# A change to a kernel

A Trainium2 kernel in raw Bass. Each change is traced through the code before it is run; then its result is given, and at the end why.

## The inputs

From the reference program:

~~~python
kernel_name = 'mk_hybrid_d2_jaxref_r8_187ce4'
~~~

The reference program's inputs, by name, type and shape:

~~~text
L0_attn_a_X: float32 [4, 512, 128]
L0_attn_a_Wq: float32 [128, 1024]
L0_attn_a_Wk: float32 [128, 256]
L0_attn_a_Wv: float32 [128, 256]
L0_attn_a_Wpost: float32 [1024, 128]
L0_attn_b_Wq: float32 [128, 256]
L0_attn_b_Wk: float32 [128, 256]
L0_attn_b_Wv: float32 [128, 128]
L0_attn_b_Wo: float32 [128, 128]
L0_attn_b_lambda_q1: float32 [8]
L0_attn_b_lambda_k1: float32 [8]
L0_attn_b_lambda_q2: float32 [8]
L0_attn_b_lambda_k2: float32 [8]
L0_attn_b_gamma: float32 [128]
L0_attn_b_beta: float32 [128]
L0_ffn_W_r: float32 [128, 128]
L0_ffn_W_k: float32 [128, 128]
L0_ffn_W_v: float32 [128, 128]
L0_ffn_mu_r: float32 [128]
L0_ffn_mu_k: float32 [128]
L1_attn_a_cpe1_w: float32 [128, 1, 3]
L1_attn_a_cpe1_b: float32 [128]
L1_attn_a_norm1_g: float32 [128]
L1_attn_a_norm1_b: float32 [128]
L1_attn_a_in_w: float32 [128, 128]
L1_attn_a_in_b: float32 [128]
L1_attn_a_actp_w: float32 [128, 128]
L1_attn_a_actp_b: float32 [128]
L1_attn_a_dwc_w: float32 [128, 1, 3]
L1_attn_a_dwc_b: float32 [128]
L1_attn_a_qk_w: float32 [128, 256]
L1_attn_a_qk_b: float32 [256]
L1_attn_a_lepe_w: float32 [128, 1, 3]
L1_attn_a_lepe_b: float32 [128]
L1_attn_a_out_w: float32 [128, 128]
L1_attn_a_out_b: float32 [128]
L1_attn_a_cpe2_w: float32 [128, 1, 3]
L1_attn_a_cpe2_b: float32 [128]
L1_attn_a_norm2_g: float32 [128]
L1_attn_a_norm2_b: float32 [128]
L1_attn_a_fc1_w: float32 [128, 512]
L1_attn_a_fc1_b: float32 [512]
L1_attn_a_fc2_w: float32 [512, 128]
L1_attn_a_fc2_b: float32 [128]
L1_attn_b_wq_w: float32 [128, 128]
L1_attn_b_wq_b: float32 [128]
L1_attn_b_wk_w: float32 [128, 128]
L1_attn_b_wk_b: float32 [128]
L1_attn_b_wv_w: float32 [128, 128]
L1_attn_b_wv_b: float32 [128]
L1_attn_b_wo_w: float32 [128, 128]
L1_attn_b_wo_b: float32 [128]
L1_ffn_w_router: float32 [128, 8]
L1_ffn_w_gating: float32 [128, 8]
L1_ffn_w_gate: float32 [8, 128, 512]
L1_ffn_w_up: float32 [8, 128, 512]
L1_ffn_w_down: float32 [8, 512, 128]
~~~

## The kernel

This version passes the check below. Parts that the changes do not touch are left out, as marked.

~~~python
from contextlib import ExitStack
import numpy as np
import concourse.bass as bass
from concourse import mybir
P = 128
C = 128
B = 4
T = 512
N = B * T
NT = N // P
TPC = T // P
HH = 4
D8 = 8
DA = 64
NE = 8
FF = 512
FB = FF // P
UNITS = HH * TPC
LEAD_A = 3
LEAD_N = 8
RECIP_AT, PROJECT_AT, ADD_AT, TURN_AT = 10, 5, 9, 12
SPLIT8 = 3
ROWS8 = SPLIT8 * SPLIT8 * D8
SHIFT8 = 96
NSH = 2 * HH
EPS = 1e-5
F32 = mybir.dt.float32
BF16 = mybir.dt.bfloat16
ALU = mybir.AluOpType
ACT = mybir.ActivationFunctionType
AX = mybir.AxisListType
W_COLS = [
# ... lines 33 to 39 left out
K_COLS = [("ident", 128), ("mean", 128), ("rope", 128), ("ropeT", 128), ("block", 128), ("pick", 6)]
V_COLS = [
# ... lines 42 to 47 left out
LAMBDA_INIT = 0.8 - 0.6 * float(np.exp(-0.3 * 11))
def offsets(cols):
    at, out = 0, {}
    for name, n in cols:
        out[name] = (at, n)
        at += n
    return out, at
def few(g, n):
    return isinstance(g, int) and g < n
def run_groups(eng, ng, body, head=2, tail=2):
    loops = (ng - head - tail) // 3
    for g in range(head):
        body(g, g % 3, g // 3)
    with eng.Fori(0, loops) as t:
        for q in range(head, head + 3):
            body(3 * t + q, q % 3, t + q // 3)
    for g in range(3 * loops + head, ng):
        body(g, g % 3, g // 3)
def build(nc, x_in, wts, cst, vec, moe_w, stack_const, ident_bf, out):
    wofs, wn = offsets(W_COLS)
    kofs, kn = offsets(K_COLS)
    with ExitStack() as ctx:
        def sb(name, shape, dt=F32):
            return ctx.enter_context(nc.sbuf_tensor(name, shape, dt))
        sems = {}
        def sem(name):
            if name not in sems:
                sems[name] = ctx.enter_context(nc.semaphore(name))
            return sems[name]
        def dram(name, shape, dt):
            return nc.dram_tensor(name, shape, dt, kind="Internal").ap()
        a_q = dram("a_q", (16, 2, DA, HH, T), BF16)
        a_k = dram("a_k", (16, 2, DA, T), BF16)
        a_v = dram("a_v", (16, P, TPC, DA), F32)
        n_q = dram("n_q", (32, SPLIT8, D8, HH, T), BF16)
        n_k = dram("n_k", (32, SPLIT8, D8, HH, T), BF16)
# ... lines 84 to 87 left out
        u_buf = sb("u_buf", [P, 2 * N])
        sq = sb("sq", [P, N])
        std = sb("std", [P, N])
        pbuf = sb("pbuf", [P, 8, T])
        parts_out = sb("parts_out", [P, 4, SPLIT8, T], BF16)
        arena = sb("arena", [P, 6 * N])
        wsb = sb("wsb", [P, wn])
        ksb = sb("ksb", [P, kn])
        vsb = sb("vsb", [P, len(V_COLS)])
        moe = sb("moe", [P, 3, NE, FF])
        identb = sb("identb", [P, P], BF16)
        wog = xn[:, 0:6 * P].rearrange("p (m n) -> p m n", m=3)
        osum = sq[:, 0:2 * T].rearrange("p (s t) -> p s t", s=2)
        osum3 = sq[:, 0:3 * T].rearrange("p (s t) -> p s t", s=3)
        n_inv = std[:, 2 * T:3 * T]
        onorm = std[:, 0:2 * T].rearrange("p (s t) -> p s t", s=2)
        maskrow = sq[:, N // 2:N].bitcast(BF16)
        mx = sb("mx", [P, UNITS])
        shift = sb("shift", [P, TPC, 2, HH], BF16)
        small = sb("small", [P, 64])
        dev = sb("dev", [P, NT])
        rdev = sb("rdev", [P, NT])
        rsum = sb("rsum", [P, UNITS])[:, :]
        ps = ctx.enter_context(nc.psum_tensor("ps", [P, 8, T], F32))
        def w(name, a=0, n=None):
            o, full = wofs[name]
            return wsb[:, o + a:o + a + (full - a if n is None else n)]
        def k(name):
            o, n = kofs[name]
            return ksb[:, o:o + n]
        def v(name):
            i = V_COLS.index(name)
            return vsb[:, i:i + 1]
        def ch(t, c):
            return t[:, c * T:(c + 1) * T]
        def bf_view(at, n):
            return arena[:, at:at + n // 2].bitcast(BF16)
        st_a = [bf_view(1024 * i, 2048).rearrange("p (h t) -> p h t", h=HH) for i in range(3)]
        st_b = [bf_view(3072 + 1024 * i, 2048).rearrange("p (h t) -> p h t", h=HH) for i in range(3)]
# ... lines 127 to 141 left out
        tscore = [ps[:, 2 + i, :] for i in range(2)]
        o_bank = [ps[:, 4 + i, :] for i in range(2)]
        sh_bank, pr_bank = ps[:, 6, :], ps[:, 7, :]
        n_score = [ps[:, i, :] for i in range(3)]
        n_tscore = [ps[:, 3 + i, :] for i in range(3)]
# ... lines 147 to 149 left out
        def link(dve, ins):
            dchain[0] += 1
            ins.then_inc(sem("dve_chain"), 1)
            dve.wait_ge(sem("dve_chain"), dchain[0])
        def stage_end(eng, s):
            eng.drain().then_inc(sem("stage_done"), 1)
            eng.wait_ge(sem("stage_done"), 5 * s)
        def ln_pe(pe, i, src, src_ready=None):
# ... lines 158 to 161 left out
            for c in range(B):
                pe.wait_ge(sem("ln_sq"), B * i + c + 1)
                for j in range(TPC):
                    last = nc.tensor.matmul(bankB[c][:, j:j + 1], sq[:, c * T + j * P:c * T + (j + 1) * P],
                                            k("mean")[:, 0:1], start=True, stop=True)
                last.then_inc(sem("ln_var"), 1)
# ... lines 168 to 174 left out
        def ln_act(act, i, dst):
            for c in range(B):
                act.wait_ge(sem("ln_cent"), B * i + c + 1)
                nc.scalar.activation(ch(sq, c), ch(dst, c), ACT.Square).then_inc(sem("ln_sq"), 1)
            for c in range(B):
                act.wait_ge(sem("ln_var"), B * i + c + 1)
                nc.scalar.activation(dev[:, TPC * c:TPC * (c + 1)], bankB[c][:, 0:TPC], ACT.Sqrt, bias=v("eps")) \
                    .then_inc(sem("ln_std"), 1)
# ... lines 183 to 197 left out
        def conv_dve(dve, dst, src, c, center, left, right, bias):
            d, s = ch(dst, c), ch(src, c)
            link(dve, nc.vector.tensor_scalar(d, s, v(center), v(bias), ALU.mult, ALU.add))
            link(dve, nc.vector.scalar_tensor_tensor(d[:, 1:T], s[:, 0:T - 1], v(left), d[:, 1:T], ALU.mult, ALU.add))
            return nc.vector.scalar_tensor_tensor(d[:, 0:T - 1], s[:, 1:T], v(right), d[:, 0:T - 1],
                                                  ALU.mult, ALU.add)
        x_tok = sq[:, :].rearrange("p (t c) -> p t c", t=NT)
        def load_sp(sp):
            sp.dma_start(x_tok, x_in.rearrange("b (t p) c -> p (b t) c", p=P)).then_inc(sem("x_loaded"), 16)
            sp.dma_start(ksb[:, :], cst).then_inc(sem("const_loaded"), 16)
            sp.dma_start(vsb[:, :], vec).then_inc(sem("const_loaded"), 16)
            sp.dma_start(identb[:, :], ident_bf).then_inc(sem("const_loaded"), 16)
            sp.dma_start(wsb[:, :], wts).then_inc(sem("weights_loaded"), 16)
            sp.dma_start(moe[:, :, :, :], moe_w).then_inc(sem("moe_loaded"), 16)
            sp.wait_ge(sem("x_loaded"), 16)
            sp.wait_ge(sem("const_loaded"), 48)
        def load_pe(pe):
            pe.wait_ge(sem("x_loaded"), 16)
            pe.wait_ge(sem("const_loaded"), 48)
            for t in range(NT):
                nc.tensor.transpose(ps[:, t // TPC, (t % TPC) * P:(t % TPC + 1) * P], x_tok[:, t, :],
                                    k("ident")).then_inc(sem("x_turned"), 1)
        def load_act(act):
            for c in range(B):
                act.wait_ge(sem("x_turned"), TPC * (c + 1))
                nc.scalar.activation(ch(x, c), bankA[c], ACT.Copy).then_inc(sem("x_set"), 1)
        NQA, NKA = 8, 2
        NPA = NQA + NKA
        def aproj_pe(pe):
# ... lines 227 to 238 left out
            for t in range(NT):
# ... lines 240 to 242 left out
                else:
                    pe.wait_ge(sem("a_vset"), t - 7)
                nc.tensor.matmul(ps[:, n % 8, 0:HH * DA], xn[:, t * P:(t + 1) * P], w("a_wv"), start=True,
                                 stop=True).then_inc(sem("a_vproj"), 1)
        def aproj_act(act):
            ln_act(act, 0, xn)
            for n in range(NPA * B):
                act.wait_ge(sem("a_proj"), n + 1)
                if n >= 4:
                    act.wait_ge(sem(f"a_put{n % 4}"), 16 * (n // 4))
                    act.wait_ge(sem("a_lo"), n - 3)
                nc.scalar.activation(parts_out[:, n % 4, 0, :], ps[:, n % 8, :], ACT.Copy).then_inc(sem("a_hi"), 1)
            for t in range(NT):
                act.wait_ge(sem("a_vproj"), t + 1)
                nc.scalar.activation(v_wide[:, t, :], ps[:, (NPA * B + t) % 8, 0:HH * DA],
                                     ACT.Copy).then_inc(sem("a_vset"), 1)
        def aproj_dve(dve):
            ln_dve(dve, 0, x, xn)
            for n in range(NPA * B):
                dve.wait_ge(sem("a_hi"), n + 1)
                if n >= 4:
                    dve.wait_ge(sem(f"pool_put{n % 4}"), 16 * (n // 4))
                nc.vector.tensor_tensor(parts_out[:, n % 4, 1, :], ps[:, n % 8, :], parts_out[:, n % 4, 0, :],
                                        ALU.subtract).then_inc(sem("a_lo"), 1)
        def a_store(eng, part, ready, put):
            for n in range(NPA * B):
                b, j = n // NPA, n % NPA
                eng.wait_ge(sem(ready), n + 1)
                if j < NQA:
                    dst = a_q[HH * b + j // 2, part, :, 2 * (j % 2):2 * (j % 2) + 2, :].rearrange("d h t -> h d t")
                else:
                    g = HH * b + 2 * (j - NQA)
                    dst = a_k[g:g + 2, part, :, :]
                eng.dma_start(dst, parts_out[:, n % 4, part, :]).then_inc(sem(f"{put}{n % 4}"), 16)
        def aproj_sp(sp):
            a_store(sp, 0, "a_hi", "a_put")
            for t in range(NT):
                sp.wait_ge(sem("a_vset"), t + 1)
                b, i = t // TPC, t % TPC
                sp.dma_start(a_v[HH * b:HH * b + HH, :, i, :].rearrange("g p d -> p g d"),
                             v_wide[:, t, :].rearrange("p (g d) -> p g d", g=HH)).then_inc(sem("a_vput"), 16)
            for i in range(4):
                sp.wait_ge(sem(f"a_put{i}"), 16 * NPA * B // 4)
            sp.wait_ge(sem("a_vput"), 16 * NT)
        def aproj_pool(pool):
            for c in range(B):
                pool.wait_ge(sem("ln_out"), c + 1)
                nc.gpsimd.tensor_tensor(ch(x, c), ch(x, c), ch(xn, c), ALU.add).then_inc(sem("x_plus_n"), 1)
            a_store(pool, 1, "a_lo", "pool_put")
            for i in range(4):
                pool.wait_ge(sem(f"pool_put{i}"), 16 * NPA * B // 4)
        NGA = 16
        def aload(sp, g, m):
            s = sem(f"a_got{m}")
            sp.dma_start(st_a[m], a_q[bass.ds(g, 1), 0].rearrange("g d h t -> g d (h t)").broadcast_to([2, DA, HH * T])).then_inc(s, 16)
            sp.dma_start(st_b[m][0:DA], a_q[bass.ds(g, 1), 1].rearrange("g d h t -> (g d) h t")).then_inc(s, 16)
            sp.dma_start(ka[m], a_k[bass.ds(g, 1)].rearrange("g a d t -> (g a d) t")).then_inc(s, 16)
            sp.dma_start(st_c[m][0:DA], a_k[bass.ds(g, 1), 0].rearrange("g d t -> d g t")
                         .broadcast_to([DA, HH, T])).then_inc(s, 16)
            sp.dma_start(va[m][:, :, DA:2 * DA], a_v[bass.ds(g, 1)].rearrange("g p k d -> (g p) k d")).then_inc(s, 16)
        def a_sp(sp):
            for m in range(3):
                sp.dma_start(st_c[m][DA:DA + NSH], stack_const[24:24 + NSH].rearrange("p (h t) -> p h t", h=HH)) \
                    .then_inc(sem("a_sel"), 16)
            aload(sp, 0, 0)
            aload(sp, 1, 1)
            def body(g, m, o):
                if isinstance(g, int) and g + 2 >= NGA:
                    return
                if not (isinstance(g, int) and g == 0):
                    sp.wait_ge(sem("a_av"), UNITS * g)
                aload(sp, g + 2, (m + 2) % 3)
            run_groups(sp, NGA, body)
            sp.wait_ge(sem("a_sel"), 48)
        def a_pe(pe):
            def pass1(m, u, slot):
                h, i = u // TPC, u % TPC
                q = slice(i * P, (i + 1) * P)
                nc.tensor.matmul(score[slot], st_a[m][:, h, q], ka[m], start=True, stop=False)
                nc.tensor.matmul(score[slot], st_b[m][0:DA, h, q], st_c[m][0:DA, h, :], start=False,
                                 stop=True).then_inc(sem("a_s"), 1)
            def values(g, m, u, first):
                h, i = u // TPC, u % TPC
                pe.wait_ge(sem("a_exp"), UNITS * g + u + 1)
                if i == 0 and not (first and h < 2):
                    pe.wait_ge(sem("a_oset"), HH * g + h - 1)
                o = DA if h % 2 == 0 else 0
                nc.tensor.matmul(o_bank[h % 2], va[m][:, i, o:o + P], pbuf[:, u % 4, :], start=(i == 0),
                                 stop=(i == TPC - 1)).then_inc(sem("a_av"), 1)
            def turn_sums(g, pair):
                pe.wait_ge(sem("a_oset"), HH * g + 2 * pair + 2)
                for i in range(TPC):
                    for j in range(2):
                        last = nc.tensor.matmul(sh_bank[:, 2 * i + j:2 * i + j + 1], osum[:, j, i * P:(i + 1) * P],
                                                k("pick")[:, HH + j:HH + j + 1], start=True, stop=True)
                last.then_inc(sem("a_sums"), 1)
            def spread(g, pair):
                pe.wait_ge(sem("a_rec"), 2 * g + pair + 1)
                for i in range(TPC):
                    for j in range(2):
                        last = nc.tensor.matmul(sh_bank[DA * j:DA * j + DA, i * P:(i + 1) * P],
                                                rsum[:, 2 * i + j:2 * i + j + 1].broadcast_to([P, DA]), k("ident"),
                                                start=True, stop=True)
                last.then_inc(sem("a_spread"), 1)
            def project(g, m, pair, first):
                if pair == 0:
                    pe.wait_ge(sem("a_wset"), g + 1)
                    if not first:
                        pe.wait_ge(sem("a_add"), g)
                pe.wait_ge(sem("a_norm"), HH * g + 2 * pair + 2)
                nc.tensor.matmul(pr_bank, wog[:, m, pair * P:(pair + 1) * P], onorm[:, pair, :],
                                 start=(pair == 0), stop=(pair == 1)).then_inc(sem("a_pr"), 1)
            def turn_shift(g):
                pe.wait_ge(sem("a_shift"), g + 1)
                for i in range(TPC):
                    last = nc.tensor.matmul(sh_bank[0:NSH, i * P:(i + 1) * P], shift[:, i, :, :], identb[:, :],
                                            start=True, stop=True)
                last.then_inc(sem("a_turn"), 1)
            pe.wait_ge(sem("a_got0"), 80)
            for u in range(UNITS + LEAD_A):
                if u >= 2:
                    pe.wait_ge(sem("a_max"), u - 1)
                if u == UNITS:
                    turn_shift(0)
                    pe.wait_ge(sem("a_got1"), 80)
                pass1(u // UNITS, u % UNITS, u % 2)
            def body(g, m, o):
                first = isinstance(g, int) and g == 0
                if first:
                    pe.wait_ge(sem("a_sel"), 48)
                    pe.wait_ge(sem("a_ones"), 1)
                for u in range(UNITS):
                    h, i = u // TPC, u % TPC
                    ahead, u1 = 1 + (u + LEAD_A) // UNITS, (u + LEAD_A) % UNITS
                    if not (isinstance(g, int) and g + ahead >= NGA):
                        if u1 == 0:
                            pe.wait_ge(sem(f"a_got{(m + 2) % 3}"), 80 * (o + (m + 2) // 3 + 1))
                        pe.wait_ge(sem("a_max"), UNITS * (g + ahead) + u1 - 1)
                        pass1((m + ahead) % 3, u1, u1 % 2)
                    if i == 0:
                        pe.wait_ge(sem("a_shset"), HH * g + h + 1)
                    if not (first and u < 2):
                        pe.wait_ge(sem("a_exp"), UNITS * g + u - 1)
                    q = slice(i * P, (i + 1) * P)
                    nc.tensor.matmul(tscore[u % 2], ka[m][:, q], st_a[m][:, h, :], start=True, stop=False)
                    nc.tensor.matmul(tscore[u % 2], st_c[m][0:DA + NSH, h, q], st_b[m][0:DA + NSH, h, :],
                                     start=False, stop=True).then_inc(sem("a_t"), 1)
                    if u >= 1:
                        values(g, m, u - 1, first)
                    elif not first:
                        values(g - 1, (m + 2) % 3, UNITS - 1, False)
                    if not first and u == 3:
                        pe.wait_ge(sem("a_shset"), HH * g + HH)
                        turn_sums(g - 1, 1)
                    if not first and u == 5:
                        spread(g - 1, 1)
                    if not first and u == 7:
                        project(g - 1, (m + 2) % 3, 1, first)
                    if u == 11:
                        if first:
                            pe.wait_ge(sem("a_shset"), HH)
                        turn_sums(g, 0)
                    if u == 13:
                        spread(g, 0)
                    if u == 15:
                        project(g, m, 0, first)
                        if not (isinstance(g, int) and g == NGA - 1):
                            turn_shift(g + 1)
            run_groups(pe, NGA, body)
            values(NGA - 1, (NGA - 1) % 3, UNITS - 1, False)
            turn_sums(NGA - 1, 1)
            spread(NGA - 1, 1)
            project(NGA - 1, (NGA - 1) % 3, 1, False)
        def a_act(act):
            def shifts(g, m):
                act.wait_ge(sem("a_turn"), g + 1)
                for h in range(HH):
                    nc.scalar.activation(st_b[m][DA:DA + NSH, h, :], sh_bank[0:NSH, :], ACT.Copy) \
                        .then_inc(sem("a_shset"), 1)
            shifts(0, 0)
            def copy_out(g, h, first):
                act.wait_ge(sem("a_av"), UNITS * g + TPC * h + TPC)
                if not (first and h < 2):
                    act.wait_ge(sem("a_norm"), HH * g + h - 1)
                nc.scalar.activation(osum[:, h % 2, :], o_bank[h % 2], ACT.Copy).then_inc(sem("a_oset"), 1)
            def body(g, m, o):
                first = isinstance(g, int) and g == 0
                for u in range(UNITS):
                    act.wait_ge(sem("a_t"), UNITS * g + u + 1)
                    if not (first and u < 4):
                        act.wait_ge(sem("a_av"), UNITS * g + u - 3)
                    nc.scalar.activation(pbuf[:, u % 4, :], tscore[u % 2], ACT.Exp, scale=DA ** -0.5) \
                        .then_inc(sem("a_exp"), 1)
                    if u == 1 and not first:
                        copy_out(g - 1, 3, False)
                    if u == 7:
                        copy_out(g, 0, first)
                    if u == 9:
                        copy_out(g, 1, first)
                    if u == 14:
                        copy_out(g, 2, first)
                if not (isinstance(g, int) and g == NGA - 1):
                    shifts(g + 1, (m + 1) % 3)
            run_groups(act, NGA, body)
            copy_out(NGA - 1, 3, False)
        def a_dve(dve):
            def row_max(n, u):
                dve.wait_ge(sem("a_s"), n)
                h, i = u // TPC, u % TPC
                nc.vector.reduce_max(mx[:, i * HH + h:i * HH + h + 1], score[u % 2], AX.X).then_inc(sem("a_max"), 1)
            def negate(n, g):
                dve.wait_ge(sem("a_max"), n)
                m3 = mx[:, :].rearrange("p (i h) -> p i h", i=TPC)
                nc.vector.tensor_scalar(shift[:, :, 0, :], m3, -1.0, None, ALU.mult).then_inc(sem("a_shift_hi"), 1)
                dve.wait_ge(sem("a_shift_hi"), g + 1)
                nc.vector.scalar_tensor_tensor(shift[:, :, 1, :], m3, -1.0, shift[:, :, 0, :], ALU.mult,
                                               ALU.subtract).then_inc(sem("a_shift"), 1)
                dve.wait_ge(sem("a_shift"), g + 1)
            def add(g):
                dve.wait_ge(sem("a_pr"), 2 * g + 2)
                at = (g // HH) * T
                nc.vector.tensor_tensor(x[:, bass.ds(at, T)], x[:, bass.ds(at, T)], pr_bank, ALU.add) \
                    .then_inc(sem("a_add"), 1)
            def recip(g, pair):
                dve.wait_ge(sem("a_sums"), 2 * g + pair + 1)
                nc.vector.reciprocal(rsum[:, 0:2 * TPC], sh_bank[:, 0:2 * TPC]).then_inc(sem("a_rec"), 1)
            def norm(g, pair, first):
                dve.wait_ge(sem("a_spread"), 2 * g + pair + 1)
                if not first:
                    dve.wait_ge(sem("a_pr"), 2 * g + pair - 1)
                for j in range(2):
                    r = slice(DA * j, DA * j + DA)
                    nc.vector.tensor_tensor(onorm[r, pair, :], osum[r, j, :], sh_bank[r, :], ALU.mult) \
                        .then_inc(sem("a_norm"), 1)
            for u in range(UNITS + LEAD_A):
                if u == UNITS:
                    negate(UNITS, 0)
                row_max(u + 1, u % UNITS)
            def body(g, m, o):
                first = isinstance(g, int) and g == 0
                for u in range(UNITS):
                    ahead, u1 = 1 + (u + LEAD_A) // UNITS, (u + LEAD_A) % UNITS
                    if not (isinstance(g, int) and g + ahead >= NGA):
                        row_max(UNITS * (g + ahead) + u1 + 1, u1)
                        if u1 == UNITS - 1:
                            negate(UNITS * (g + 2), g + 1)
                    if not first and u == 4:
                        recip(g - 1, 1)
                    if not first and u == 6:
                        norm(g - 1, 1, isinstance(g, int) and g == 1)
                    if not first and u == 8:
                        add(g - 1)
                    if u == 12:
                        recip(g, 0)
                    if u == 14:
                        norm(g, 0, first)
            run_groups(dve, NGA, body)
            recip(NGA - 1, 1)
            norm(NGA - 1, 1, False)
            add(NGA - 1)
        def a_pool(pool):
            for m in range(3):
                nc.gpsimd.memset(va[m][:, :, 0:DA], 1.0)
                last = nc.gpsimd.memset(va[m][:, :, 2 * DA:3 * DA], 1.0)
            last.then_inc(sem("a_ones"), 1)
            def body(g, m, o):
                if not (isinstance(g, int) and g < 3):
                    pool.wait_ge(sem("a_pr"), 2 * g - 4)
                kv = g % HH
                nc.gpsimd.tensor_copy(wog[:, m, :], wsb[:, bass.ds(kv * (2 * P) + wofs["a_wpost"][0], 2 * P)]) \
                    .then_inc(sem("a_wset"), 1)
            run_groups(pool, NGA, body, 3, 0)
        class Narrow:
            def __init__(self, n, ln, tensors, groups_per_batch, heads, bias, masked, before):
                self.n, self.ln, self.tensors, self.gpb = n, ln, tensors, groups_per_batch
                self.heads, self.bias, self.masked = heads, bias, masked
                self.ng = B * groups_per_batch
                self.before = before
                self.pool_base = 4 * NPA * B if before is None else before.pool_base + 4 * before.np
                self.np = 2 * tensors * B
            def s(self, name):
                return sem(f"n_{name}")
            def base(self, name):
                if self.before is None:
                    return 0
                e = self.before
                if name[:3] == "got":
                    return 96 * len(range(int(name[3]), e.ng, 3))
                if name[:3] == "put":
                    return 32 * (e.np // 4)
                once = {"mask": 1, "maskput": 16, "rows": 96, "ones": 1, "vproj": NT, "vset": NT}
                if name in once:
                    return once[name]
                if name in ("proj", "full", "rest", "mid", "hi", "lo"):
                    return e.np
                return e.ng * {"s": UNITS, "max": UNITS, "t": UNITS, "exp": UNITS, "shset": HH, "av": TPC,
                               "gath": 16, "recput": 16, "recgot": 16}.get(name, 1)
            def proj(self, idx):
                b, j = idx // (2 * self.tensors), idx % (2 * self.tensors)
                kind, tj = ("q", j) if j < self.tensors else ("k", j - self.tensors)
                return b, kind, tj
            def proj_pe(self, pe):
                ln_pe(pe, self.ln, x)
# ... lines 546 to 559 left out
            def proj_act(self, act):
                ln_act(act, self.ln, xn)
                def middle(idx):
                    act.wait_ge(self.s("rest"), self.base("rest") + idx + 1)
                    nc.scalar.activation(parts_out[:, idx % 4, 1, :], ch(pb[1], idx % 4), ACT.Copy) \
                        .then_inc(self.s("mid"), 1)
                for idx in range(self.np):
# ... lines 567 to 653 left out
            def load(self, sp, g, m):
# ... lines 655 to 659 left out
                sp.dma_start(st_c[m][0:ROWS8], n_k[bass.ds(g, 1)].rearrange("g a i h t -> g (a i) (h t)")
                             .broadcast_to([3, 24, HH * T])).then_inc(s, 16)
                b = g // self.gpb
                sp.dma_start(st_c[m][ROWS8:ROWS8 + 1], n_mask[bass.ds(b, 1)].unsqueeze(1).broadcast_to([1, HH, T])) \
                    .then_inc(s, 16)
                sp.dma_start(st_c[m][ROWS8 + 1:ROWS8 + 2], n_mask[bass.ds(b, 1)].unsqueeze(1)
                             .broadcast_to([1, HH, T])).then_inc(s, 16)
            def invert(self, sp, g, m):
                sp.wait_ge(self.s("oset"), self.base("oset") + g + 1)
                sp.dma_start(rsum, osum3[D8:P:32, m, :]) \
                    .then_inc(self.s("gath"), 16)
                sp.wait_ge(self.s("rec"), self.base("rec") + g + 1)
                sp.dma_start(n_rec.rearrange("j (c k) -> (j c) k", k=UNITS), rsum).then_inc(self.s("recput"), 16)
                sp.wait_ge(self.s("recput"), self.base("recput") + 16 * (g + 1))
                sp.dma_start(n_inv, n_rec.unsqueeze(1).broadcast_to([HH, P // HH, T])).then_inc(self.s("recgot"), 16)
            def main_sp(self, sp):
                self.load(sp, 0, 0)
                self.load(sp, 1, 1)
                def body(g, m, o):
                    if not (isinstance(g, int) and g + 2 >= self.ng):
                        if not few(g, 1):
                            sp.wait_ge(self.s("t"), self.base("t") + UNITS * g)
                        self.load(sp, g + 2, (m + 2) % 3)
                    if not few(g, 1):
                        self.invert(sp, g - 1, (m + 2) % 3)
                run_groups(sp, self.ng, body)
                self.invert(sp, self.ng - 1, (self.ng - 1) % 3)
            def main_pe(self, pe):
                def pass1(m, u):
                    i, h = u // HH, u % HH
                    nc.tensor.matmul(n_score[(m + u) % 3], st_a[m][0:ROWS8 + 2, h, i * P:(i + 1) * P],
                                     st_c[m][0:ROWS8 + 2, h, :], start=True, stop=True).then_inc(self.s("s"), 1)
                def values(g, m, i, first):
                    pe.wait_ge(self.s("exp"), self.base("exp") + UNITS * g + HH * (i + 1))
                    if i == 0:
                        pe.wait_ge(self.s("vst"), self.base("vst") + g + 1)
                        if not first:
                            pe.wait_ge(self.s("oset"), self.base("oset") + g)
                    for h in range(HH):
                        last = nc.tensor.matmul(n_o[32 * h:32 * h + 32, :], vn[m][:, i, h, :],
                                                pbuf[:, HH * (i % 2) + h, :], start=(i == 0), stop=(i == TPC - 1))
                    last.then_inc(self.s("av"), 1)
                def project(g, m):
                    pe.wait_ge(self.s("norm"), self.base("norm") + g + 1)
                    nc.tensor.matmul(n_x, wog[:, m, 0:P], onorm[:, 0, :], start=True, stop=True) \
                        .then_inc(self.s("pr"), 1)
                def turn_shift(g):
                    pe.wait_ge(self.s("shift"), self.base("shift") + g + 1)
                    for i in range(TPC):
                        last = nc.tensor.matmul(n_x[0:NSH, i * P:(i + 1) * P], shift[:, i, :, :], identb[:, :],
                                                start=True, stop=True)
                    last.then_inc(self.s("turn"), 1)
# ... lines 712 to 719 left out
                def body(g, m, o):
                    first = isinstance(g, int) and g == 0
                    for u in range(UNITS):
                        i, h = u // HH, u % HH
                        ahead, u1 = 1 + (u + LEAD_N) // UNITS, (u + LEAD_N) % UNITS
                        if not (isinstance(g, int) and g + ahead >= self.ng):
                            if u1 == 0:
                                got = f"got{(m + 2) % 3}"
                                pe.wait_ge(self.s(got), self.base(got) + 96 * (o + (m + 2) // 3 + 1))
                            pe.wait_ge(self.s("max"), self.base("max") + UNITS * (g + ahead) + u1 - 2)
                            pass1((m + ahead) % 3, u1)
                        if i == 0:
                            pe.wait_ge(self.s("shset"), self.base("shset") + HH * g + h + 1)
                        if not (first and u < 3):
                            pe.wait_ge(self.s("exp"), self.base("exp") + UNITS * g + u - 2)
                        nc.tensor.matmul(n_tscore[(m + u) % 3], st_c[m][0:SHIFT8 + NSH, h, i * P:(i + 1) * P],
                                         st_a[m][0:SHIFT8 + NSH, h, :], start=True, stop=True).then_inc(self.s("t"), 1)
                        if u == 2 and not first:
                            values(g - 1, (m + 2) % 3, TPC - 1, False)
                        if h == 3 and i >= 1:
                            values(g, m, i - 1, first)
                        if u == PROJECT_AT and not few(g, 2):
                            project(g - 2, (m + 1) % 3)
                        if u == TURN_AT and not (isinstance(g, int) and g == self.ng - 1):
                            if not few(g, 2):
                                pe.wait_ge(self.s("add"), self.base("add") + g - 1)
                            turn_shift(g + 1)
# ... lines 747 to 752 left out
            def main_act(self, act):
                def shift_row(g, m, h):
                    act.wait_ge(self.s("turn"), self.base("turn") + g + 1)
                    nc.scalar.activation(st_a[m][SHIFT8:SHIFT8 + NSH, h, :], n_x[0:NSH, :], ACT.Copy) \
                        .then_inc(self.s("shset"), 1)
                for h in range(HH):
                    shift_row(0, 0, h)
                def copy_out(g, m):
                    act.wait_ge(self.s("av"), self.base("av") + TPC * g + TPC)
                    if not few(g, 3):
                        act.wait_ge(self.s("norm"), self.base("norm") + g - 2)
                    nc.scalar.activation(osum3[:, m, :], n_o, ACT.Copy).then_inc(self.s("oset"), 1)
                def body(g, m, o):
                    first = isinstance(g, int) and g == 0
                    for u in range(UNITS):
                        act.wait_ge(self.s("t"), self.base("t") + UNITS * g + u + 1)
                        if u % HH == 0 and not (first and u < 2 * HH):
                            act.wait_ge(self.s("av"), self.base("av") + TPC * g + u // HH - 1)
                        nc.scalar.activation(pbuf[:, u % 8, :], n_tscore[(m + u) % 3], ACT.Exp, scale=D8 ** -0.5) \
                            .then_inc(self.s("exp"), 1)
                        if u == 4 and not first:
                            copy_out(g - 1, (m + 2) % 3)
                        if u in (TURN_AT + 1, TURN_AT + 2) and not (isinstance(g, int) and g == self.ng - 1):
                            for h in (0, 1) if u == TURN_AT + 1 else (2, 3):
                                shift_row(g + 1, (m + 1) % 3, h)
                run_groups(act, self.ng, body, 4)
                copy_out(self.ng - 1, (self.ng - 1) % 3)
            def main_dve(self, dve):
                def row_max(n, m, u):
                    dve.wait_ge(self.s("s"), self.base("s") + n)
                    nc.vector.reduce_max(mx[:, u:u + 1], n_score[(m + u) % 3], AX.X).then_inc(self.s("max"), 1)
                def negate(n, g):
                    dve.wait_ge(self.s("max"), self.base("max") + n)
                    m3 = mx[:, :].rearrange("p (i h) -> p i h", i=TPC)
                    nc.vector.tensor_scalar(shift[:, :, 0, :], m3, -1.0, None, ALU.mult).then_inc(self.s("shift_hi"), 1)
                    dve.wait_ge(self.s("shift_hi"), self.base("shift_hi") + g + 1)
                    nc.vector.scalar_tensor_tensor(shift[:, :, 1, :], m3, -1.0, shift[:, :, 0, :], ALU.mult,
                                                   ALU.subtract).then_inc(self.s("shift"), 1)
                    dve.wait_ge(self.s("shift"), self.base("shift") + g + 1)
                def recip(g):
                    if not few(g, 1):
                        dve.wait_ge(self.s("norm"), self.base("norm") + g)
                    dve.wait_ge(self.s("gath"), self.base("gath") + 16 * (g + 1))
                    nc.vector.reciprocal(rsum, rsum).then_inc(self.s("rec"), 1)
                def add(g):
                    dve.wait_ge(self.s("pr"), self.base("pr") + g + 1)
                    at = (g // self.gpb) * T
                    dst = x if self.masked else acc_narrow
                    nc.vector.tensor_tensor(dst[:, bass.ds(at, T)], dst[:, bass.ds(at, T)], n_x, ALU.add) \
                        .then_inc(self.s("add"), 1)
# ... lines 803 to 806 left out
                def body(g, m, o):
                    first = isinstance(g, int) and g == 0
                    for u in range(UNITS):
                        ahead, u1 = 1 + (u + LEAD_N) // UNITS, (u + LEAD_N) % UNITS
                        if not (isinstance(g, int) and g + ahead >= self.ng):
                            row_max(UNITS * (g + ahead) + u1 + 1, (m + ahead) % 3, u1)
                            if u1 == UNITS - 1:
                                negate(UNITS * (g + 2), g + 1)
                        if u == RECIP_AT and not first:
                            recip(g - 1)
                        if u == ADD_AT and not few(g, 2):
                            add(g - 2)
# ... lines 819 to 822 left out
            def main_pool(self, pool):
                def norm(g, m, first):
                    pool.wait_ge(self.s("recgot"), self.base("recgot") + 16 * (g + 1))
                    if not first:
                        pool.wait_ge(self.s("pr"), self.base("pr") + g)
                    nc.gpsimd.tensor_tensor(onorm[:, 0, :], osum3[:, m, :], n_inv, ALU.mult) \
                        .then_inc(self.s("norm"), 1)
                def operands(g, m):
                    b = g // self.gpb
# ... lines 832 to 848 left out
                def body(g, m, o):
                    if not few(g, 2):
                        norm(g - 2, (m + 1) % 3, few(g, 3))
                    if not (isinstance(g, int) and g == self.ng - 1):
                        if not few(g, 2):
                            pool.wait_ge(self.s("pr"), self.base("pr") + g - 1)
                        operands(g + 1, (m + 1) % 3)
# ... lines 856 to 860 left out
        def bnorm_dve(dve):
            ln_dve(dve, 3, acc_narrow, pb[0], "b_gamma", "b_beta")
            for c in range(B):
                dve.wait_ge(sem("ln_out"), B * 3 + c + 1)
                nc.vector.tensor_tensor(ch(x, c), ch(x, c), ch(pb[0], c), ALU.add).then_inc(sem("bnorm_add"), 1)
        def mix_pe(pe, r, i):
            ln_pe(pe, i, x)
            for c in range(B):
                pe.wait_ge(sem("mix_r_in"), B * r + c + 1)
                nc.tensor.matmul(bankA[c], w("f_wr"), ch(tmp[0], c), start=True, stop=True).then_inc(sem("mix_r"), 1)
                pe.wait_ge(sem("mix_k_in"), B * r + c + 1)
                nc.tensor.matmul(bankB[c], w("f_wk"), ch(tmp[1], c), start=True, stop=True).then_inc(sem("mix_k"), 1)
            for c in range(B):
                pe.wait_ge(sem("mix_sq"), B * r + c + 1)
                nc.tensor.matmul(bankB[c], w("f_wv"), ch(tmp[3], c), start=True, stop=True).then_inc(sem("mix_v"), 1)
        def mix_act(act, r, i):
            ln_act(act, i, xn)
            for c in range(B):
                act.wait_ge(sem("mix_r"), B * r + c + 1)
                nc.scalar.activation(ch(tmp[2], c), bankA[c], ACT.Sigmoid).then_inc(sem("mix_sig"), 1)
                act.wait_ge(sem("mix_k"), B * r + c + 1)
                nc.scalar.activation(ch(tmp[3], c), bankB[c], ACT.Relu).then_inc(sem("mix_relu"), 1)
                act.wait_ge(sem("mix_relu"), B * r + c + 1)
                nc.scalar.activation(ch(tmp[3], c), ch(tmp[3], c), ACT.Square).then_inc(sem("mix_sq"), 1)
# ... lines 885 to 901 left out
        EQ, EK = ub
        KF = pb[0]
        TOK = pb[1]
        KT = [parts_out[:, 2 * j:2 * j + 2, :, :].rearrange("p a b t -> p (a b t)").bitcast(F32)[:, 0:T]
# ... lines 906 to 909 left out
        def sub(t, c):
            return t[:, c * P:(c + 1) * P]
# ... lines 912 to 952 left out
            def fc2(n):
                c, f = n // FB, n % FB
                pe.wait_ge(sem("l_gelu"), n + 1)
                nc.tensor.matmul(bankB[c], w("m_fc2", f * P, P), pbuf[:, n % 8, :], start=(f == 0),
                                 stop=(f == FB - 1)).then_inc(sem("l_fc2"), 1)
# ... lines 958 to 969 left out
        def lin_act(act):
# ... lines 971 to 986 left out
            for c in range(B):
                act.wait_ge(sem("l_kt"), c + 1)
                if c >= 2:
                    act.wait_ge(sem("l_kv"), c - 1)
                nc.scalar.activation(KT[c % 2], bankB[c], ACT.Copy).then_inc(sem("l_ktset"), 1)
                act.wait_ge(sem("l_vt"), c + 1)
                nc.scalar.activation(ch(TOK, c), bankB[c], ACT.Copy).then_inc(sem("l_vtset"), 1)
            for c in range(B):
                act.wait_ge(sem("l_den"), c + 1)
# ... lines 996 to 1066 left out
        NU = NE * FB
# ... lines 1068 to 1078 left out
                def weights(e):
                    if e == 0:
                        pe.wait_ge(sem("e_cwc"), cc + 1)
                    else:
                        pe.wait_ge(sem("e_xs"), cc * NE + e)
                    for j in range(TPC):
                        last = nc.tensor.matmul(w_bank[:, j * P:(j + 1) * P],
                                                cwc[:, j * NE + e:j * NE + e + 1].broadcast_to([P, P]), k("ident"),
                                                start=True, stop=True)
                    last.then_inc(sem("e_w"), 1)
                def down(n):
                    e, f = n // FB, n % FB
                    pe.wait_ge(sem("e_hid"), cc * NU + n + 1)
                    nc.tensor.matmul(y_bank, moe[:, 2, e, f * P:(f + 1) * P], hid[n % 4], start=(n == 0),
                                     stop=(n == NU - 1)).then_inc(sem("e_down"), 1)
# ... lines 1094 to 1122 left out
        def moe_dve(dve, r, i):
# ... lines 1124 to 1136 left out
            link(dve, nc.vector.reciprocal(red[:, 0:NT], red[:, 0:NT]))
            nc.vector.tensor_tensor(cw3, cw3, red[:, 0:NT].unsqueeze(2).broadcast_to([P, NT, NE]), ALU.mult).then_inc(sem("e_cw"), 1)
            dve.wait_ge(sem("e_cw"), r + 1)
            with dve.Fori(0, B) as c:
# ... lines 1141 to 1143 left out
                def scaled(e):
                    dve.wait_ge(sem("e_w"), cc * NE + e + 1)
                    nc.vector.tensor_tensor(xs[e % 2], xn[:, at], w_bank, ALU.mult).then_inc(sem("e_xs"), 1)
# ... lines 1147 to 1159 left out
        def out_pe(pe):
            for t in range(NT):
                nc.tensor.transpose(ps[:, t // TPC, (t % TPC) * P:(t % TPC + 1) * P], x[:, t * P:(t + 1) * P],
                                    k("ident")).then_inc(sem("y_turned"), 1)
        def out_act(act):
            for c in range(B):
                act.wait_ge(sem("y_turned"), TPC * (c + 1))
                nc.scalar.activation(ch(sq, c), bankA[c], ACT.Copy).then_inc(sem("y_set"), 1)
        def out_sp(sp):
            for c in range(B):
                sp.wait_ge(sem("y_set"), c + 1)
                sp.dma_start(out[c].rearrange("(t p) c -> p t c", p=P),
                             ch(sq, c).rearrange("p (t c) -> p t c", t=TPC)).then_inc(sem("y_out"), 16)
            sp.wait_ge(sem("y_out"), 16 * B)
        @block.sync
# ... lines 1175 to 1320 left out
    pick = (rows[:, None] == np.array([D8, 32 + D8, 64 + D8, 96 + D8, DA, 0])).astype(np.float32)
# ... lines 1322 to 1328 left out
def kernel(**inputs):
# ... lines 1330 to 1334 left out
    def narrow(wt, tensors):
        return wt.reshape(C, tensors, 4, HH, D8).transpose(0, 1, 2, 4, 3).reshape(C, -1)
    def narrow_vec(b):
        return b.reshape(4, HH, D8).transpose(0, 2, 1).reshape(-1)
    def out_rows(wt, groups, per_head):
        o = np.zeros((P, groups, C), np.float32)
        for g in range(groups):
            for j in range(HH):
                hd = (HH * g + j) // per_head
                o[32 * j:32 * j + D8, g] = wt[hd * D8:(hd + 1) * D8]
        return o.reshape(P, -1)
# ... lines 1346 to 1385 left out
    aps = [nc.dram_tensor(n, t.shape, mybir.dt.from_np(t.dtype), kind="ExternalInput").ap() for n, t in arrays.items()]
    out = nc.dram_tensor("out", (B, T, C), F32, kind="ExternalOutput").ap()
# ... lines 1388 to 1391 left out
~~~

## The check

Each version is built for the chip and then run in the instruction-level simulator with its race detector on. The run must end, and the outputs must be finite and agree with the reference within bounds. A version can fail by a data race, a semaphore race, a deadlock, NaN or inf, wrong values, a read of memory that it has not written, or a refusal by the build. The simulator fills memory that was never written with NaN and refuses most reads of bytes that still belong to an earlier tile.

## Change 1, to the kernel above

~~~diff
--- before.py
+++ after.py
@@ -99,7 +99,9 @@
         wog = xn[:, 0:6 * P].rearrange("p (m n) -> p m n", m=3)
         osum = sq[:, 0:2 * T].rearrange("p (s t) -> p s t", s=2)
         osum3 = sq[:, 0:3 * T].rearrange("p (s t) -> p s t", s=3)
+        osum4 = sq[:, :].rearrange("p (s t) -> p s t", s=HH)
         n_inv = std[:, 2 * T:3 * T]
+        inv = std[:, 2 * T:4 * T].rearrange("p (s t) -> p s t", s=2)
         onorm = std[:, 0:2 * T].rearrange("p (s t) -> p s t", s=2)
         maskrow = sq[:, N // 2:N].bitcast(BF16)
         mx = sb("mx", [P, UNITS])
@@ -306,13 +308,20 @@
                     .then_inc(sem("a_sel"), 16)
             aload(sp, 0, 0)
             aload(sp, 1, 1)
+            def swap_sums(g, pair):
+                sp.wait_ge(sem("a_oset"), HH * g + 2 * pair + 2)
+                sp.dma_start(inv[0:DA, pair, :], osum4[DA:2 * DA, 2 * pair, :]).then_inc(sem("a_swap"), 16)
+                sp.dma_start(inv[DA:2 * DA, pair, :], osum4[0:DA, 2 * pair + 1, :]).then_inc(sem("a_swap"), 16)
             def body(g, m, o):
-                if isinstance(g, int) and g + 2 >= NGA:
-                    return
-                if not (isinstance(g, int) and g == 0):
-                    sp.wait_ge(sem("a_av"), UNITS * g)
-                aload(sp, g + 2, (m + 2) % 3)
+                if not (isinstance(g, int) and g + 2 >= NGA):
+                    if not few(g, 1):
+                        sp.wait_ge(sem("a_av"), UNITS * g)
+                    aload(sp, g + 2, (m + 2) % 3)
+                if not few(g, 1):
+                    swap_sums(g - 1, 1)
+                swap_sums(g, 0)
             run_groups(sp, NGA, body)
+            swap_sums(NGA - 1, 1)
             sp.wait_ge(sem("a_sel"), 48)
         def a_pe(pe):
             def pass1(m, u, slot):
@@ -329,21 +338,6 @@
                 o = DA if h % 2 == 0 else 0
                 nc.tensor.matmul(o_bank[h % 2], va[m][:, i, o:o + P], pbuf[:, u % 4, :], start=(i == 0),
                                  stop=(i == TPC - 1)).then_inc(sem("a_av"), 1)
-            def turn_sums(g, pair):
-                pe.wait_ge(sem("a_oset"), HH * g + 2 * pair + 2)
-                for i in range(TPC):
-                    for j in range(2):
-                        last = nc.tensor.matmul(sh_bank[:, 2 * i + j:2 * i + j + 1], osum[:, j, i * P:(i + 1) * P],
-                                                k("pick")[:, HH + j:HH + j + 1], start=True, stop=True)
-                last.then_inc(sem("a_sums"), 1)
-            def spread(g, pair):
-                pe.wait_ge(sem("a_rec"), 2 * g + pair + 1)
-                for i in range(TPC):
-                    for j in range(2):
-                        last = nc.tensor.matmul(sh_bank[DA * j:DA * j + DA, i * P:(i + 1) * P],
-                                                rsum[:, 2 * i + j:2 * i + j + 1].broadcast_to([P, DA]), k("ident"),
-                                                start=True, stop=True)
-                last.then_inc(sem("a_spread"), 1)
             def project(g, m, pair, first):
                 if pair == 0:
                     pe.wait_ge(sem("a_wset"), g + 1)
@@ -391,27 +385,15 @@
                         values(g, m, u - 1, first)
                     elif not first:
                         values(g - 1, (m + 2) % 3, UNITS - 1, False)
-                    if not first and u == 3:
-                        pe.wait_ge(sem("a_shset"), HH * g + HH)
-                        turn_sums(g - 1, 1)
-                    if not first and u == 5:
-                        spread(g - 1, 1)
-                    if not first and u == 7:
-                        project(g - 1, (m + 2) % 3, 1, first)
-                    if u == 11:
-                        if first:
-                            pe.wait_ge(sem("a_shset"), HH)
-                        turn_sums(g, 0)
-                    if u == 13:
-                        spread(g, 0)
-                    if u == 15:
-                        project(g, m, 0, first)
-                        if not (isinstance(g, int) and g == NGA - 1):
-                            turn_shift(g + 1)
+                    if u == 4 and not first:
+                        project(g - 1, (m + 2) % 3, 0, few(g, 2))
+                    if u == 12 and not first:
+                        project(g - 1, (m + 2) % 3, 1, False)
+                    if u == 15 and not (isinstance(g, int) and g == NGA - 1):
+                        turn_shift(g + 1)
             run_groups(pe, NGA, body)
             values(NGA - 1, (NGA - 1) % 3, UNITS - 1, False)
-            turn_sums(NGA - 1, 1)
-            spread(NGA - 1, 1)
+            project(NGA - 1, (NGA - 1) % 3, 0, False)
             project(NGA - 1, (NGA - 1) % 3, 1, False)
         def a_act(act):
             def shifts(g, m):
@@ -422,9 +404,9 @@
             shifts(0, 0)
             def copy_out(g, h, first):
                 act.wait_ge(sem("a_av"), UNITS * g + TPC * h + TPC)
-                if not (first and h < 2):
-                    act.wait_ge(sem("a_norm"), HH * g + h - 1)
-                nc.scalar.activation(osum[:, h % 2, :], o_bank[h % 2], ACT.Copy).then_inc(sem("a_oset"), 1)
+                if not first:
+                    act.wait_ge(sem("a_norm"), HH * g + h - 3)
+                nc.scalar.activation(osum4[:, h, :], o_bank[h % 2], ACT.Copy).then_inc(sem("a_oset"), 1)
             def body(g, m, o):
                 first = isinstance(g, int) and g == 0
                 for u in range(UNITS):
@@ -434,7 +416,7 @@
                     nc.scalar.activation(pbuf[:, u % 4, :], tscore[u % 2], ACT.Exp, scale=DA ** -0.5) \
                         .then_inc(sem("a_exp"), 1)
                     if u == 1 and not first:
-                        copy_out(g - 1, 3, False)
+                        copy_out(g - 1, 3, few(g, 2))
                     if u == 7:
                         copy_out(g, 0, first)
                     if u == 9:
@@ -463,17 +445,17 @@
                 at = (g // HH) * T
                 nc.vector.tensor_tensor(x[:, bass.ds(at, T)], x[:, bass.ds(at, T)], pr_bank, ALU.add) \
                     .then_inc(sem("a_add"), 1)
-            def recip(g, pair):
-                dve.wait_ge(sem("a_sums"), 2 * g + pair + 1)
-                nc.vector.reciprocal(rsum[:, 0:2 * TPC], sh_bank[:, 0:2 * TPC]).then_inc(sem("a_rec"), 1)
-            def norm(g, pair, first):
-                dve.wait_ge(sem("a_spread"), 2 * g + pair + 1)
+            def recip(g, pair, i):
+                dve.wait_ge(sem("a_swap"), 32 * (2 * g + pair + 1))
+                q = slice(i * P, (i + 1) * P)
+                nc.vector.reciprocal(inv[:, pair, q], inv[:, pair, q]).then_inc(sem("a_rec"), 1)
+            def norm(g, pair, j, first):
                 if not first:
                     dve.wait_ge(sem("a_pr"), 2 * g + pair - 1)
-                for j in range(2):
-                    r = slice(DA * j, DA * j + DA)
-                    nc.vector.tensor_tensor(onorm[r, pair, :], osum[r, j, :], sh_bank[r, :], ALU.mult) \
-                        .then_inc(sem("a_norm"), 1)
+                dve.wait_ge(sem("a_rec"), TPC * (2 * g + pair + 1))
+                r = slice(DA * j, DA * j + DA)
+                nc.vector.tensor_tensor(onorm[r, pair, :], osum4[r, 2 * pair + j, :], inv[r, pair, :], ALU.mult) \
+                    .then_inc(sem("a_norm"), 1)
             for u in range(UNITS + LEAD_A):
                 if u == UNITS:
                     negate(UNITS, 0)
@@ -486,19 +468,23 @@
                         row_max(UNITS * (g + ahead) + u1 + 1, u1)
                         if u1 == UNITS - 1:
                             negate(UNITS * (g + 2), g + 1)
-                    if not first and u == 4:
-                        recip(g - 1, 1)
-                    if not first and u == 6:
-                        norm(g - 1, 1, isinstance(g, int) and g == 1)
-                    if not first and u == 8:
+                    if u in (0, 1) and not first:
+                        norm(g - 1, 0, u, few(g, 2))
+                    if 4 <= u < 8 and not first:
+                        recip(g - 1, 1, u - 4)
+                    if u in (8, 9) and not first:
+                        norm(g - 1, 1, u - 8, few(g, 2))
+                    if 11 <= u < 15:
+                        recip(g, 0, u - 11)
+                    if u == 15 and not first:
                         add(g - 1)
-                    if u == 12:
-                        recip(g, 0)
-                    if u == 14:
-                        norm(g, 0, first)
             run_groups(dve, NGA, body)
-            recip(NGA - 1, 1)
-            norm(NGA - 1, 1, False)
+            for j in range(2):
+                norm(NGA - 1, 0, j, False)
+            for i in range(TPC):
+                recip(NGA - 1, 1, i)
+            for j in range(2):
+                norm(NGA - 1, 1, j, False)
             add(NGA - 1)
         def a_pool(pool):
             for m in range(3):
~~~

### Trace

1. The hunks in order.
- Views: `osum4` is all of `sq` (4 x 512 columns) and `inv` is `std[:, 1024:2048]`.
- `a_sp`: adds `swap_sums` (two DMAs on `a_swap`) and removes the early return.
- `a_pe`: removes `turn_sums` and `spread`, and with them `a_sums`, `a_spread` and their use of `sh_bank`. `project` moves to u=4 and u=12 of the next group.
- `a_act`: `copy_out` writes `osum4[:, h]` and waits on `a_norm` at `HH*g+h-3`.
- `a_dve`: `recip` runs in four quarters on `inv`, `norm` is split by j, and `add` moves to u=15.

2. Shapes and memory. `sq` and `std` are [128, 2048] fp32, so `osum4` slots are 0:512 up to 1536:2048, and `inv` ends at 2048 while `onorm` ends at 1024. `maskrow` overlaps slots 2 and 3, and its writer is in unprinted narrow code. No printed attention line uses it, and `stage_end` separates stages. No allocation is added.

3. Are the right sums moved? `values` uses o=DA for even h, giving values in rows 0:64 and ones-sums in rows 64:128; odd h is the opposite. `inv[0:DA] <- osum4[DA:2*DA, 2*pair]` and `inv[DA:2*DA] <- osum4[0:DA, 2*pair+1]` put each sum beside its values. `norm` reads `osum4[r]` and `inv[r]` from the same start partition (0 or 64), so the Vector quadrant warning does not apply. All operands are in SBUF.

4. Is `osum4[:, h]` overwritten early? copy_out(g,h) waits `a_norm >= 4g+h-3`. norm(g-1, pair, j) makes the count 4(g-1)+2*pair+j+1, which is exactly 4g+h-3 for h=2*pair+j. For g=1, h=0 that is 1. The swap DMAs also read the slot; norm follows recip, which waited for 32 per pair. This ordering holds as long as that count means those two DMAs.

5. Is `inv[:, pair]` overwritten early? swap(g,0) waits `a_oset >= 4g+2`, and copy_out(g,1) waited for `a_norm` 4g-2, both norms of (g-1,0). swap(g,1) waits 4g+4, and copy_out(g,3) waited for 4g. Recips make `a_rec` 4(2g+pair+1), the value norm waits for, so the same-engine read after write has its semaphore.

6. `onorm` and `pr_bank`. norm(g,pair) waits `a_pr >= 2g+pair-1`, which is project(g-1,pair). project(g,0) waits `a_add >= g`, which is add(g-1). `few(g, 2)` is true at g=1 for calls on group 0, and head=2 keeps that g an int. `wog`: pool waits 2g-4, which is project(g-3,1), the last user of the slot.

7. `sh_bank` now holds only shifts. turn_shift(g+2) at u=15 of body g+1 follows the u=12 wait for `a_shset` 4(g+1)+4, so all four ACT reads are complete. The score slot order is unchanged.

8. Deadlock, middle group g=5. DVE u=11 waits `a_swap` 352. SP needs `a_oset` 22, from ACT u=9, which needs `a_av` 88 from PE u=8. PE u=8 needs `a_max` from DVE u=6. PE u=12 needs `a_norm` 20, given by DVE u=9. DVE u=4 needs swap(4,1): `a_oset` 20 from ACT u=1, fed by PE u=0 and u=1. DVE u=15 waits `a_pr` 10, from PE u=12. SP's load for g+2 needs `a_av` 80, set at PE u=0, before its swap waits. The chain moves.

9. Tail. project(15,0) waits `a_add` 15, and add(14) at DVE u=15 waits `a_pr` 30 from PE u=12. norm(15,1) waits `a_pr` 30, and project(15,1) waits `a_norm` 64. It terminates.

10. `a_swap` is one semaphore for all swaps. Can a later swap's increments meet an earlier wait? For swap(g,1) against the wait of recip(g,0,0) with g<15: swap(g,1) needs copy_out(g,3) in ACT body g+1, which needs `a_t` of body g+1. That needs `a_shset`, `turn_shift(g+1)` and `a_shift`, from negate at DVE u=12. DVE passed the `a_swap` wait at u=11 first, so these are ordered.

11. For swap(g+1,0) against the wait of recip(g,1,0), with g+1<15: it needs ACT u=9, thus PE u=9, which waits for `a_max` 16(g+2)+11. That row_max is at DVE u=7, after the `a_swap` wait at u=4. Ordered again.

12. Body 15 has no row_max, negate or pass1, because `g + ahead >= NGA`. recip(14,1,0) at DVE u=4 waits `a_swap >= 960`. swap(15,0) needs `a_oset` 62: copy_out(15,1), whose waits are `a_av` 248 and `a_norm` 58. norm(14,0,1) at DVE u=1 supplies 58, and PE up to u=11 waits on nothing later from DVE. SP does not wait for swap(14,1) to finish before issuing swap(15,0). Its increments are therefore not ordered after the wait for 960.

13. The same holds for recip(15,0,0), which waits 992. swap(15,1) needs `a_oset` 64: copy_out(15,3) with `a_norm` 60 (DVE u=9) and `a_av` 256. None of that requires the wait at DVE u=11 to have passed. So four DMAs of 16 can be in flight while the wait needs two particular ones.

14. Does one issuing queue order them? The Trainium skill's DMA page says completion is not FIFO per issuing engine, and that two DMAs in flight sharing one semaphore can let a wait pass before the earlier has landed. The printed code keeps `a_got{m}` and `a_put{n%4}` per slot, while `a_swap` is not split. In time, swap(15,0) is issued about eight exp steps after swap(14,1), so values would normally come out right; the ordering is what is missing.

15. Weighing: data placement, counts, buffer reuse and progress close. The open fault is the last group's `a_swap` waits at 960 and 992, which increments of the following swap can help meet. A detector that works from ordering should report this as a semaphore race. One that orders a queue's DMAs or looks only at the times of the run would let it through. The forecast is a semaphore race, with a real chance of passing.

Verdict before the run: it fails with a semaphore race (chance of passing: 42 in 100).

### Result

The version failed with a semaphore race.

~~~text
SemaphoreRace: SP (I-355) increments semaphore 117:a_swap from 960 to 976 and is not ordered after DVE (I-5401)'s wait for it >= 960, which can be met by SP (I-352) (incremented it to 944), SP (I-353) (incremented it to 960) and also by SP (I-353) (incremented it to 960) and this update: on hardware the wait may pass after either.
~~~

## Trying a fix

Step 12 found it: I-352 and I-353, ending at 944 and 960, fit swap(14,1), and I-355 begins swap(15,0). Each pair needs its own count: `copy_out(g+1,2*pair+1)` waits for both norms of (g,pair), after recip's wait. This also mends step 13's 992.

~~~diff
--- before.py
+++ after.py
@@ -311,6 +311,6 @@
             def swap_sums(g, pair):
                 sp.wait_ge(sem("a_oset"), HH * g + 2 * pair + 2)
-                sp.dma_start(inv[0:DA, pair, :], osum4[DA:2 * DA, 2 * pair, :]).then_inc(sem("a_swap"), 16)
-                sp.dma_start(inv[DA:2 * DA, pair, :], osum4[0:DA, 2 * pair + 1, :]).then_inc(sem("a_swap"), 16)
+                sp.dma_start(inv[0:DA, pair, :], osum4[DA:2 * DA, 2 * pair, :]).then_inc(sem(f"a_swap{pair}"), 16)
+                sp.dma_start(inv[DA:2 * DA, pair, :], osum4[0:DA, 2 * pair + 1, :]).then_inc(sem(f"a_swap{pair}"), 16)
             def body(g, m, o):
                 if not (isinstance(g, int) and g + 2 >= NGA):
@@ -447,5 +447,5 @@
                     .then_inc(sem("a_add"), 1)
             def recip(g, pair, i):
-                dve.wait_ge(sem("a_swap"), 32 * (2 * g + pair + 1))
+                dve.wait_ge(sem(f"a_swap{pair}"), 32 * (g + 1))
                 q = slice(i * P, (i + 1) * P)
                 nc.vector.reciprocal(inv[:, pair, q], inv[:, pair, q]).then_inc(sem("a_rec"), 1)
~~~

Each semaphore gains 32 per group, so the wait for 32 * (g + 1) needs both DMAs of that pair. The next swap on it follows `a_norm` 4g+2 or 4g+4, hence the earlier wait, in body 15 too. One more semaphore is allocated, and no new wait is added. The remaining risk is a second fault hidden by the first, such as the reuse of `sq` and `std` beside left-out lines; it looks small. Chance of passing: 90 in 100.

The patched version passed the check.

The run confirms that separate counts for the pairs remove the reported race, and nothing that it hid showed. Not run on a chip. The patch cures the fault and adds no wait: swaps of different pairs can still be in flight together, and the change is kept whole. One semaphore more is used. The 992 wait was never reported, so its mending rests on the code.

## Why change 1 failed

The deciding rule, on the Trainium skill's DMA page: a DMA runs on up to 16 engines, whose completions add to the semaphore separately, not FIFO per issuing engine, so with two DMAs in flight on one semaphore the later can fill the count that the earlier one should reach.

Before the change no DMA stood in this path. `recip` waited for `a_sums`, which matmuls in PE's program order raised, and the sums went through `sh_bank`.

A chip could be harmed too: `reciprocal` could read stale `inv` bytes (not run).

The trace in hindsight. The forecast was right. Step 12 decided it, and step 14 supplied the rule. The doubt left open in step 15, whether the checker orders one queue's DMAs, is settled by the message.

Step 15 is loosely worded in "the last group's `a_swap` waits at 960 and 992": 960 is group 14's wait, executed in body 15; only 992 is group 15's.

Step 13's second unordered wait recounts correctly but was not reported.

To carry over. When several DMAs that can be in flight together count on one semaphore, check for each wait that every increment it does not count is ordered after the wait or after the increments it counts, and repeat the check in the final iterations, where look-ahead work and the waits that come with it drop out.
